# A change to a kernel

A Trainium2 kernel in raw Bass. Each change is traced through the code before it is run; then its result is given, and at the end why.

## The inputs

The reference program's inputs, by name, type and shape:

~~~text
x: float32 [1250, 1024]
src: int32 [20000]
dst: int32 [20000]
edge_weight: float32 [20000]
L0_gnn_qmask: float32 [50, 60, 2]
L0_gnn_W1: float32 [1024, 512]
L0_gnn_b1: float32 [512]
L0_gnn_gate_w: float32 [4, 1024, 1]
L0_gnn_gate_b: float32 [4, 1]
L1_gnn_bias: float32 [1024]
L2_gnn_W: float32 [1024, 1024]
L2_gnn_b: float32 [1024]
L3_gnn_W: float32 [1024, 1024]
L3_gnn_a: float32 [1, 2048]
~~~

## The kernel

This version passes the check below. Parts that the changes do not touch are left out, as marked.

~~~python
from contextlib import ExitStack
import concourse.bass as bass
from concourse import mybir
ALU = mybir.AluOpType
ACT = mybir.ActivationFunctionType
AX_X = mybir.AxisListType.X
F32 = mybir.dt.float32
F32R = mybir.dt.float32r
BF16 = mybir.dt.bfloat16
F16 = mybir.dt.float16
I32 = mybir.dt.int32
I16 = mybir.dt.int16
P = 128
D = 1024
HID = 512
GATES = 4
N = 1250
E = 20000
T = -(-N // P)
NP = T * P
# ... lines 21 to 23 left out
QW = P // WIN
WINDOWS = T * QW
CHUNKS = 5
# ... lines 27 to 31 left out
HT = T // 2
BANK = 512
GRP = 2
GROUPS = T // GRP
GC = GRP * P
# ... lines 37 to 39 left out
EPS_GAT = 1e-5
SLOPE = 0.1
KIB = 1024
def build_program(nc, x, src, dst, edge_weight, w1, b1, gate_w, gate_b, bias1, w2, b2, w3, att, out):
# ... lines 44 to 46 left out
    R_Y = base
    R_W = R_Y + 80 * KIB
    R_C = R_W + 64 * KIB
    R_X = R_C + T * NP * 2
    R_S = R_X + 32 * KIB
    places = [R_S]
    def at(name, shape, dtype, offset):
        return nc.alloc_sbuf_tensor_at(name, shape, dtype, offset=offset)
# ... lines 55 to 62 left out
    def sem(name):
        return ctx.enter_context(nc.semaphore(name))
    def sems(name, n):
        return [sem(f"{name}{i}") for i in range(n)]
    ps = ctx.enter_context(nc.psum_tensor("ps", [P, 8 * BANK], F32))
    x1_dram = nc.dram_tensor("x_after_0", (NP, D), F32).ap()
    x2_dram = nc.dram_tensor("x_after_1", (NP, D), F32).ap()
    x3_dram = nc.dram_tensor("x_after_2", (NP, D), F32).ap()
    count_dram = nc.dram_tensor("count_rows", (NP, NP), I16).ap()
    wt_dram = nc.dram_tensor("weight_rows", (NP, D), F32).ap()
    xin = [at(f"xin{b}", [P, D], F32, R_X + b * 4 * KIB) for b in range(2)]
    xres = [at(f"xres{b}", [P, D], F32, R_X + (8 + 4 * b) * KIB) for b in range(2)]
# ... lines 75 to 91 left out
    b1_all = at("b1_all", [P, HID], F32, R_Y + 60 * KIB)
    PIECE = HALF * 4
    piece = [R_X + 16 * KIB + n * PIECE for n in range(6)]
    piece += [R_Y + 66 * KIB + HT * P * 4 + n * PIECE for n in range(2 * SLOTS - 6)]
    assert piece[-1] + PIECE <= R_W
    mask = [at(f"mask{k}", [P, HALF], F32, piece[2 * k]) for k in range(SLOTS)]
    mask_lo = [at(f"mask_lo{k}", [P, HALF], F32R, piece[2 * k]) for k in range(SLOTS)]
    mask_hi = [at(f"mask_hi{k}", [P, HALF], F32R, piece[2 * k + 1]) for k in range(SLOTS)]
    y_all = at("y_all", [P, T, 2, D], F32R, R_Y + 64 * KIB)
    y_hi = [y_all[:, s, 0, :] for s in range(T)]
# ... lines 102 to 112 stand in the diff
    def build(name, shape, dtype):
        size = 4 if dtype in (F32, I32) else 2
        for n in shape[1:]:
            size *= n
# ... lines 117 to 119 left out
        return at(name, shape, dtype, offset)
    onehot = [[build(f"onehot{r}_{j}", [P, NP], BF16) for j in range(QW)] for r in range(2)]
# ... lines 122 to 135 left out
    ident = small("ident", [P, P], F32)
    ones = small("ones", [P, P], F32)
    ones_r = small("ones_r", [P, 2], F32R)
# ... lines 139 to 153 left out
    v = small("v", [P, T], F32)
    al = small("al", [P, T], F32)
    ar = small("ar", [P, T], F32)
    al_col = [small(f"al_col{b}", [P, 2], F32) for b in range(2)]
# ... lines 158 to 164 stand in the diff
    xin_landed = sems("xin_landed", 2)
    ln_chain = sem("ln_chain")
    var_ready = sem("var_ready")
    root_ready = sem("root_ready")
# ... lines 169 to 173 left out
    product_ready = sems("product_ready", 2)
    product_read = sems("product_read", 2)
# ... lines 176 to 181 left out
    class Dense:
        def __init__(self, n):
            self.n = n
        def pairs(self, i):
            return HT * self.n + i
        def tiles(self, t):
            return T * self.n + t
    dense = [Dense(n) for n in range(4)]
# ... lines 190 to 244 left out
    cnt_ready = sem("cnt_ready")
    cnt_used = sems("cnt_used", SLOTS)
    agg_ready = sem("agg_ready")
    agg_read = sem("agg_read")
    agg_chain = sem("agg_chain")
    agg_landed = sems("agg_landed", 2)
    agg_stored = sems("agg_stored", 2)
    b2_landed = sem("b2_landed")
    bias1_landed = sem("bias1_landed")
    att_landed = sem("att_landed")
# ... lines 255 to 262 stand in the diff
    exp_ready = sem("exp_ready")
    att_e_ready = sem("att_e_ready")
    att_hi_ready = sem("att_hi_ready")
    att_lo_ready = sem("att_lo_ready")
    att_used = sem("att_used")
    gat_ready = sem("gat_ready")
    gat_read = sem("gat_read")
    den_taken = sem("den_taken")
    elu_added = sem("elu_added")
    gat_pos_ready = sem("gat_pos_ready")
    gat_chain = sem("gat_chain")
    gat_neg_ready = sem("gat_neg_ready")
    gat_exp_ready = sem("gat_exp_ready")
    gat_landed = sems("gat_landed", 2)
    gat_added = sem("gat_added")
    gat_stored = sems("gat_stored", 2)
    al_copied = sem("al_copied")
    gb_chain = sem("gb_chain")
    block = ctx.enter_context(nc.Block())
    NHALF = [1, 2, 2, 2]
    W_RAW = [w1_raw, wt_raw, w_raw, w_raw]
    W_HI = [w1_hi, wt_hi, w_hi, w_hi]
# ... lines 285 to 291 stand in the diff
        for k in ks:
            if k % 2 == 0:
                act.wait_ge(w_landed[k // 2], 16 * (d.n + 1))
            nc.scalar.activation(W_HI[d.n][:, k, :], W_RAW[d.n][:, k, :], ACT.Copy).then_inc(w_hi_ready, 1)
# ... lines 296 to 300 left out
    def stats_dve(dve, d, i, b):
        t = 2 * i + b
        dve.wait_ge(xin_landed[b], 16 * d.pairs(i + 1))
        for half in range(2):
            nc.vector.bn_stats(stats[b][:, half, :], xin[b][:, half * 512:(half + 1) * 512]).then_inc(ln_chain, 1)
        settled(dve, ln_chain, LN_STEPS * d.tiles(t) + 2)
        nc.vector.bn_aggr(mv[b][:, :], stats[b][:, :, :].rearrange("p a s -> p (a s)")).then_inc(ln_chain, 1)
        dve.wait_ge(ln_chain, LN_STEPS * d.tiles(t) + 3)
        nc.vector.tensor_scalar(ln[b][:, 0:1], mv[b][:, 1:2], EPS_LN, None, ALU.add).then_inc(var_ready, 1)
    def scale_dve(dve, d, i, b):
        t = 2 * i + b
        ve, root, r0, q, c, scale = (ln[b][:, j:j + 1] for j in range(6))
        dve.wait_ge(root_ready, d.tiles(t + 1))
        nc.vector.reciprocal(r0, root).then_inc(ln_chain, 1)
        dve.wait_ge(ln_chain, LN_STEPS * d.tiles(t) + 4)
        nc.vector.scalar_tensor_tensor(q, r0, r0, ve, ALU.mult, ALU.mult).then_inc(ln_chain, 1)
        dve.wait_ge(ln_chain, LN_STEPS * d.tiles(t) + 5)
        nc.vector.tensor_scalar(c, q, -0.5, 1.5, ALU.mult, ALU.add).then_inc(ln_chain, 1)
        dve.wait_ge(ln_chain, LN_STEPS * d.tiles(t) + 6)
        nc.vector.tensor_tensor(scale, r0, c, ALU.mult).then_inc(ln_chain, 1)
        dve.wait_ge(ln_chain, LN_STEPS * d.tiles(t) + 7)
        nc.vector.tensor_scalar(q, mv[b][:, 0:1], scale, -1.0, ALU.mult, ALU.mult).then_inc(scale_ready, 1)
    def root_act(act, d, i, b):
        act.wait_ge(var_ready, d.tiles(2 * i + b + 1))
        nc.scalar.activation(ln[b][:, 1:2], ln[b][:, 0:1], ACT.Sqrt).then_inc(root_ready, 1)
    def h_act(act, d, i, b):
        act.wait_ge(scale_ready, d.tiles(2 * i + b + 1))
        nc.scalar.activation(xin[b][:, :], xin[b][:, :], ACT.Relu, bias=ln[b][:, 3:4],
                             scale=ln[b][:, 5:6]).then_inc(h_ready, 1)
    def transposed_act(act, d, i, b):
        t = 2 * i + b
        act.wait_ge(h_transposed[b], d.pairs(i + 1))
        nc.scalar.activation(hT_hi[b][:, :, :].rearrange("p k m -> p (k m)"), TRANSPOSED,
                             ACT.Copy).then_inc(hT_hi_ready, 1)
    def transposed_dve(dve, d, i, b):
        t = 2 * i + b
        dve.wait_ge(hT_hi_ready, d.tiles(t + 1))
# ... lines 338 to 340 left out
    def transpose_pe(pe, d, i, b):
        t = 2 * i + b
        pe.wait_ge(h_ready, d.tiles(t + 1))
        pe.wait_ge(hT_lo_ready, d.tiles(t))
        for k in range(KT):
            last = nc.tensor.transpose(TRANSPOSED[:, k * P:(k + 1) * P], xin[b][:, k * P:(k + 1) * P], ident[:, :])
        last.then_inc(h_transposed[b], 1)
    def product_pe(pe, d, i, b, first, transpose_next):
        t = 2 * i + b
        hi, lo = W_HI[d.n], W_LO[d.n]
        pe.wait_ge(hT_lo_ready, d.tiles(t + 1))
        pe.wait_ge(product_read[b], d.pairs(i))
        for k in range(KT):
            if k == KT // 2 and transpose_next is not None:
                transpose_next()
            if first:
                pe.wait_ge(w_lo_ready, KT * d.n + k + 1)
            for left, rights in ((hT_hi[b], (hi, lo)), (hT_lo[b], (hi,))):
                for half in range(NHALF[d.n]):
                    for right in rights:
                        last = nc.tensor.matmul(PRODUCT[b][:, half * BANK:(half + 1) * BANK], left[:, k, :],
                                                right[:, k, half * BANK:(half + 1) * BANK],
# ... lines 363 to 369 stand in the diff
            free(0)
        product_pe(pe, d, 0, 0, True, lambda: transpose_pe(pe, d, 0, 1))
        if free is not None:
            free(1)
        product_pe(pe, d, 0, 1, False, lambda: transpose_pe(pe, d, 1, 0))
        with pe.Fori(1, HT - 1) as i:
# ... lines 376 to 383 stand in the diff
            split_dve(dve, d, range(KT))
            stats_dve(dve, d, 0, 1)
            transposed_dve(dve, d, 0, 0)
            scale_dve(dve, d, 0, 1)
        with dve.Fori(0, HT - 1) as i:
            for b in range(2):
                stats_dve(dve, d, i + 1, b)
                transposed_dve(dve, d, i + b, 1 - b)
                scale_dve(dve, d, i + 1, b)
                finish(i, b)
        if nxt is not None:
            stats_dve(dve, nxt, 0, 0)
        transposed_dve(dve, d, HT - 1, 1)
        if nxt is not None:
            scale_dve(dve, nxt, 0, 0)
        finish(HT - 1, 0)
        if nxt is not None:
            split_dve(dve, nxt, range(KT))
# ... lines 402 to 409 stand in the diff
            split_act(act, d, range(KT))
            root_act(act, d, 0, 1)
            transposed_act(act, d, 0, 0)
            h_act(act, d, 0, 1)
        with act.Fori(0, HT - 1) as i:
            for b in range(2):
                root_act(act, d, i + 1, b)
                transposed_act(act, d, i + b, 1 - b)
                h_act(act, d, i + 1, b)
                finish(i, b)
        if nxt is not None:
            root_act(act, nxt, 0, 0)
        transposed_act(act, d, HT - 1, 1)
        if nxt is not None:
            h_act(act, nxt, 0, 0)
        finish(HT - 1, 0)
        if nxt is not None:
            act.wait_ge(half_added, T)
            split_act(act, nxt, range(KT))
# ... lines 429 to 434 stand in the diff
            eng.dma_start(W_RAW[d.n][:, 2 * q:2 * q + 2, :],
                          dram[2 * q * P:(2 * q + 2) * P, :].rearrange("(k p) n -> p k n", p=P)
                          ).then_inc(w_landed[q], 16)
    settles = sem("settles")
    def settled(eng, semaphore, value):
        eng.wait_ge(semaphore, value)
        eng.sem_inc(settles, 1)
    @block.sync
    def _(sp):
# ... lines 444 to 447 left out
        sp.dma_start(xin[0][:, :], x[0:P, :]).then_inc(xin_landed[0], 16)
        load_weights(sp, d, w1)
        sp.dma_start(xin[1][:, :], x[P:2 * P, :]).then_inc(xin_landed[1], 16)
        with sp.Fori(1, HT - 1) as i:
            for b in range(2):
                settled(sp, h_transposed[b], d.pairs(i))
                sp.dma_start(xin[b][:, :], x[rows(2 * i + b), :]).then_inc(xin_landed[b], 16)
        sp.wait_ge(h_transposed[0], d.pairs(HT - 1))
        sp.dma_start(xin[0][:, :], x[(T - 2) * P:(T - 1) * P, :]).then_inc(xin_landed[0], 16)
        sp.wait_ge(h_transposed[1], d.pairs(HT - 1))
        sp.dma_start(xin[1][0:N - (T - 1) * P, :], x[(T - 1) * P:N, :]).then_inc(xin_landed[1], 16)
        def load_edges(i, b):
            for j in range(QW):
                start = sp.value_load(starts[0:1, bass.ds(QW * (2 * i + b) + j, 1)], min_val=0, max_val=E - CAP)
                cols = slice(j * CHUNKS, (j + 1) * CHUNKS)
                for to, of in ((ends_raw[b][:, 0, cols], src), (ends_raw[b][:, 1, cols], dst), (ew[b][:, cols], edge_weight)):
                    sp.dma_start(to, of[bass.ds(start, CAP)].rearrange("(p c) -> p c", c=CHUNKS)).then_inc(ends_landed[b], 16)
# ... lines 465 to 467 left out
        for b in range(2):
            sp.wait_ge(product_read[b], d.pairs(HT))
# ... lines 470 to 500 left out
        def load_x1(i):
            for b in range(2):
# ... lines 503 to 505 left out
                sp.dma_start(xin[b][:, :], x1_dram[rows(2 * i + b), :]).then_inc(xin_landed[b], 16)
        for b in range(2):
            sp.wait_ge(h_transposed[b], d.pairs(0))
        load_x1(0)
        sp.dma_start(row_all[:, :], bias1.partition_broadcast(P)).then_inc(bias1_landed, 16)
# ... lines 511 to 516 left out
        with sp.Fori(0, HT) as i:
            for b in range(2):
                settled(sp, stored[b], 16 * dense[1].pairs(i + 1))
                settled(sp, h_transposed[b], d.pairs(i))
                sp.dma_start(xin[b][:, :], x2_dram[rows(2 * i + b), :]).then_inc(xin_landed[b], 16)
        sp.wait_ge(res_added, dense[1].tiles(T))
        sp.dma_start(row_all[:, :], b2.partition_broadcast(P)).then_inc(b2_landed, 16)
        for b in range(2):
            sp.wait_ge(product_ready[b], d.pairs(HT))
        load_weights(sp, dense[3], w3)
        d = dense[3]
        with sp.Fori(0, HT) as i:
            for b in range(2):
# ... lines 530 to 537 stand in the diff
                       allow_small_or_imprecise_dtypes=True).then_inc(iota_done, 1)
        nc.gpsimd.memset(ones[:, :], 1.0).then_inc(consts_done, 1)
        nc.gpsimd.memset(zeros[:, :], 0.0).then_inc(consts_done, 1)
        pool.wait_ge(consts_done, 1)
        nc.gpsimd.affine_select(out=ident[:, :], in_=ones[:, :], pattern=[[-1, P]], compare_op=ALU.is_equal, fill=0.0,
                                base=0, channel_multiplier=1).then_inc(consts_done, 1)
        d = dense[0]
        def first_half(i, b, n):
            if not isinstance(i, int) or i > 0:
                settled(pool, stored[b], 16 * d.pairs(i))
            pool.dma_start(xres[b][0:n, 0:HID], x[bass.ds((2 * i + b) * P, n), 0:HID]).then_inc(res_landed[b], 16)
            settled(pool, res_landed[b], 16 * d.pairs(i + 1))
            settled(pool, product_read[b], d.pairs(i + 1))
            nc.gpsimd.tensor_tensor(xres[b][:, 0:HID], xres[b][:, 0:HID], g[:, bass.ds(2 * i + b, 1), :].rearrange("p a n -> p (a n)"),
                                    ALU.add).then_inc(res_added, 1)
            settled(pool, res_added, d.tiles(2 * i + b + 1))
            pool.dma_start(x1_dram[rows(2 * i + b), 0:HID], xres[b][:, 0:HID]).then_inc(stored[b], 16)
# ... lines 555 to 614 left out
        half = [xres[c % 2][:, c // 2 * HID:(c // 2 + 1) * HID] for c in range(4)]
# ... lines 616 to 622 left out
        for t in range(T):
# ... lines 624 to 627 left out
            pool.dma_start(x1_dram[t * P:(t + 1) * P, HID:D], half[t % 4]).then_inc(half_stored[t % 2], 16)
# ... lines 629 to 632 left out
        def load1(i, b):
            pool.dma_start(xres[b][:, :], x1_dram[rows(2 * i + b), :]).then_inc(res_landed[b], 16)
        def store1(i, b):
            t = 2 * i + b
            settled(pool, product_read[b], d.pairs(i + 1))
            nc.gpsimd.tensor_tensor(xres[b][:, :], xres[b][:, :], row_all[:, :], ALU.add).then_inc(res_added, 1)
            settled(pool, res_added, d.tiles(t + 1))
            pool.dma_start(x2_dram[rows(t), :], xres[b][:, :]).then_inc(stored[b], 16)
# ... lines 641 to 651 left out
        def load2(i, b):
            pool.dma_start(xres[b][:, :], x2_dram[rows(2 * i + b), :]).then_inc(agg_landed[b], 16)
        def store2(i, b):
            settled(pool, agg_read, 2 * GRP + 2 * i + b + 1)
            pool.dma_start(x3_dram[rows(2 * i + b), :], xres[b][:, :]).then_inc(agg_stored[b], 16)
            settled(pool, agg_stored[b], 16 * (i + 1))
        load2(0, 0)
        load2(0, 1)
        with pool.Fori(0, HT - 1) as i:
            for b in range(2):
                store2(i, b)
                load2(i + 1, b)
# ... lines 664 to 684 stand in the diff
    BLOCKS = [(0, BANK), (BANK, 2 * BANK), (2 * BANK, NP)]
# ... lines 686 to 694 stand in the diff
    def _(act):
        dense_act(act, dense[0], lambda i, b: None)
        def take_rows(i, b, weights):
# ... lines 698 to 705 left out
            nc.scalar.activation(count_f[b][:, :], COUNTS, ACT.Copy,
                                 accum_out=deg[:, bass.ds(a, 1)]).then_inc(counts_copied, 1)
            if weights:
                act.wait_ge(onehot_used[ring], CHUNKS * i + use + 1)
                act.wait_ge(weights_stored[b], 16 * i)
                nc.scalar.activation(weight_row[b][:, :], WEIGHTS, ACT.Copy).then_inc(weights_copied, 1)
            act.wait_ge(count_transposed[b], i + 1)
            nc.scalar.activation(countT[:, :, bass.ds(a * P, P)], COUNT_T.rearrange("p (s n) -> p s n", n=P),
                                 ACT.Copy).then_inc(countT_ready, 1)
# ... lines 715 to 742 left out
        def g_split(t):
            nc.scalar.activation(g_hi[:, t, :], g[:, t, :], ACT.Identity,
                                 scale=dis[:, 0, t:t + 1]).then_inc(g_hi_ready, 1)
# ... lines 746 to 757 left out
        def half_act(q, r, h, split, last=False):
# ... lines 759 to 802 left out
        def y_act(d, i, b):
            t = 2 * i + b
            act.wait_ge(product_ready[b], d.pairs(i + 1))
            if d.n == 2:
                nc.scalar.activation(y_all[:, bass.ds(t, 1), 0, :].rearrange("p a n -> p (a n)"), PRODUCT[b], ACT.Identity,
                                     scale=dis[:, 1, bass.ds(t, 1)]).then_inc(y_hi_ready, 1)
            else:
                nc.scalar.activation(y_all[:, bass.ds(t, 1), 0, :].rearrange("p a n -> p (a n)"), PRODUCT[b],
                                     ACT.Copy).then_inc(y_hi_ready, 1)
        dense_act(act, dense[2], lambda i, b: y_act(dense[2], i, b))
        def counts_act(grp, s):
            act.wait_ge(cnt_used[s % SLOTS], 2 * grp + s // SLOTS)
            nc.scalar.activation(cnt2[s % SLOTS][:, :], countT[:, s, bass.ds(grp * GC, GC)],
                                 ACT.Copy).then_inc(cnt_ready, 1)
        for b in range(2):
            act.wait_ge(product_ready[b], dense[2].pairs(HT))
        act.wait_ge(loops_added, T)
        for grp in range(2):
# ... lines 821 to 823 left out
        with act.Fori(2, GROUPS - 1) as grp:
            for s in range(T):
                counts_act(grp, s)
        for s in range(T):
            counts_act(GROUPS - 1, s)
            if s == SLOTS - 1:
                for b in range(2):
# ... lines 831 to 879 stand in the diff
        dve.wait_ge(dst_landed, 16)
        nc.vector.tensor_copy(dst_f[0:EP, :], dst_raw[0:EP, :]).then_inc(below_chain, 1)
        dve.wait_ge(below_chain, 1)
        nc.vector.tensor_tensor(below[0:EP, :, :], dst_f[0:EP, :].unsqueeze(1).to_broadcast([EP, WINDOWS, EC]),
                                iota_f[0:EP, :].rearrange("p (w i) -> p w i", i=WIN)[:, :, 0:1].to_broadcast([EP, WINDOWS, EC]),
                                ALU.is_lt).then_inc(below_chain, 1)
        dve.wait_ge(below_chain, 2)
        nc.vector.tensor_reduce(below_n[0:EP, :], below[0:EP, :, :], AX_X, ALU.add).then_inc(below_chain, 1)
# ... lines 888 to 892 left out
        nc.vector.tensor_copy(ones_r[:, :], ones[:, 0:2]).then_inc(below_chain, 1)
        d0 = dense[0]
        def x1(i, b):
            dve.wait_ge(product_ready[b], d0.pairs(i + 1))
            nc.vector.tensor_tensor(g[:, bass.ds(2 * i + b, 1), :].rearrange("p a n -> p (a n)"), PRODUCT[b][:, 0:HID],
                                    b1_all[:, :], ALU.add).then_inc(product_read[b], 1)
# ... lines 899 to 1020 left out
        def half_dve(q, h, nxt, last=False):
# ... lines 1022 to 1076 left out
        for t in range(T):
            nc.vector.tensor_tensor(countT[:, t, t * P:(t + 1) * P], countT[:, t, t * P:(t + 1) * P], ident[:, :],
                                    ALU.add).then_inc(loops_added, 1)
        dense_dve(dve, d1, residual, dense[2])
        d2 = dense[2]
        def y_rest(i, b):
            t = 2 * i + b
            dve.wait_ge(y_hi_ready, t + 1)
            nc.vector.scalar_tensor_tensor(y_all[:, bass.ds(t, 1), 1, :].rearrange("p a n -> p (a n)"), PRODUCT[b], dis[:, 1, bass.ds(t, 1)],
                                           y_all[:, bass.ds(t, 1), 0, :].rearrange("p a n -> p (a n)").bitcast(F32),
                                           ALU.mult, ALU.subtract).then_inc(product_read[b], 1)
        dense_dve(dve, d2, y_rest)
        def gcn_out(grp, j):
# ... lines 1090 to 1095 left out
            nc.vector.scalar_tensor_tensor(sums, sums, dis[:, 1, t:t + 1], row_all[:, :], ALU.mult, ALU.add).then_inc(agg_chain, 1)
            dve.wait_ge(agg_chain, t + 1)
            dve.wait_ge(agg_landed[j], 16 * (grp + 1))
            nc.vector.scalar_tensor_tensor(xres[j][:, :], sums, 0.0, xres[j][:, :], ALU.max, ALU.add).then_inc(agg_read, 1)
        dve.wait_ge(b2_landed, 16)
        dve.sem_inc(agg_read, 2 * GRP)
        for grp in range(GROUPS):
            if grp == 2:
                split_dve(dve, dense[3], range(KT))
            if grp == GROUPS - 1:
# ... lines 1106 to 1108 left out
                transposed_dve(dve, dense[3], 0, 0)
            for j in range(GRP):
                gcn_out(grp, j)
        d3 = dense[3]
# ... lines 1113 to 1122 stand in the diff
                                    ALU.subtract).then_inc(product_read[b], 1)
# ... lines 1124 to 1139 stand in the diff
            nc.vector.tensor_scalar(att_e[s][:, :], al_all[:, bass.ds(grp * GC, GC)], ar[:, s:s + 1], None, ALU.add).then_inc(logit_ready, 1)
            dve.wait_ge(logit_ready, T * grp + s + 1)
            nc.vector.scalar_tensor_tensor(att_e[s][:, :], att_e[s][:, :], SLOPE, att_e[s][:, :], ALU.mult, ALU.max).then_inc(leaky_ready, 1)
        def att_of(grp, s):
            dve.wait_ge(exp_ready, T * grp + s + 1)
# ... lines 1145 to 1174 stand in the diff
                elif not last:
# ... lines 1176 to 1198 stand in the diff
        pe.wait_ge(below_chain, 3)
        nc.tensor.matmul(ps[0:1, 7 * BANK:7 * BANK + WINDOWS], ones[0:EP, 0:1], below_n[0:EP, :],
                         start=True, stop=True).then_inc(below_summed, 1)
        dense_pe(pe, dense[0])
        for b in range(2):
            pe.wait_ge(product_read[b], dense[0].pairs(HT))
# ... lines 1205 to 1243 left out
        with pe.If(whole == 0):
            pe.sem_inc(gen_used, 1)
            dsel = sel[0][:, :, :, :].rearrange("p k a i -> p k (a i)").rearrange("p k (c m) -> p k c m", m=P)
            with pe.Fori(0, T) as a:
# ... lines 1248 to 1251 left out
                with pe.Fori(0, GENERAL_CHUNKS) as c:
                    n = a * GENERAL_CHUNKS + c
                    pe.wait_ge(gen_ready, n + 1)
                    for q in range(CHUNKS):
                        right = onehot[q // QW][q % QW]
# ... lines 1257 to 1280 left out
        def half_pe(q, r, h):
            for s in range(T):
# ... lines 1283 to 1291 left out
                for dd in range(HT):
                    if s == 0:
                        pe.wait_ge(sum_read, HT * q - HT + dd + 1) if q_has_before(q) else None
                    cols = slice(dd * P, (dd + 1) * P)
# ... lines 1296 to 1301 left out
        def q_has_before(q):
            return not (isinstance(q, int) and q == 0)
# ... lines 1304 to 1312 left out
        dense_pe(pe, dense[1], dense[2], lambda b: pe.wait_ge(sum_read, T * GATES - 1 + b))
        dense_pe(pe, dense[2])
        def gcn_pe(grp, sums):
            for s in range(T):
# ... lines 1317 to 1319 left out
                pe.wait_ge(product_read[s % 2], dense[2].pairs(s // 2 + 1))
                pe.wait_ge(cnt_ready, T * grp + s + 1)
                for j in range(GRP):
                    if s == 0:
                        pe.wait_ge(agg_read, GRP * grp + j + 1)
                        pe.wait_ge(product_read[0], dense[2].pairs(HT))
                    left = cnt2[k][:, j * P:(j + 1) * P]
                    for n in range(2):
                        out_n = sums[j][:, n * BANK:(n + 1) * BANK]
                        nc.tensor.matmul(out_n, left, y_hi[s][:, n * BANK:(n + 1) * BANK], start=(s == 0), stop=False)
                        last = nc.tensor.matmul(out_n, left, y_lo[s][:, n * BANK:(n + 1) * BANK], start=False, stop=(s == T - 1))
                    if s == T - 1 and j == 0:
                        last.then_inc(agg_ready, 1)
                last.then_inc(cnt_used[k], 1)
        with pe.Fori(0, GROUPS // 2) as i:
# ... lines 1335 to 1369 stand in the diff
def kernel(**inputs):
    import numpy as np
    import concourse.bacc as bacc
# ... lines 1373 to 1383 left out
~~~

## The check

Each version is built for the chip and then run in the instruction-level simulator with its race detector on. The run must end, and the outputs must be finite and agree with the reference within bounds. A version can fail by a data race, a semaphore race, a deadlock, NaN or inf, wrong values, a read of memory that it has not written, or a refusal by the build. The simulator fills memory that was never written with NaN and refuses most reads of bytes that still belong to an earlier tile. The race detector takes semaphore waits and drains, with what follows from them, as order. Queue order serves between TensorE's matmuls and transposes, except in the row-tile case below; on another engine it does not order a compute instruction's write after an earlier compute instruction's read, whatever the distance. It also counts as data races, when nothing orders them, two engines on one PSUM bank and 32-partition quadrant, reads included; two matmuls from different row tiles of one tiling mode into one bank and quadrant; and two Pool instructions in which different Q7 cores both read or both write the same 16 partitions, the cores being counted from each operand's start partition. A wait on an engine's compute instruction covers its earlier compute instructions. Most reads of SBUF or PSUM bytes last written under another tensor's name are refused, padding included.

## Change 1, to the kernel above

~~~diff
--- before.py
+++ after.py
@@ -102,11 +102,15 @@
     y_lo = [y_all[:, s, 1, :] for s in range(T)]
     cnt2 = [at(f"cnt2_{k}", [P, GC], F32R, R_X + 24 * KIB + k * GC * 4) for k in range(SLOTS)]
     att_all = at("att_all", [P, 2 * D], F32, R_X + 8 * KIB)
-    att_e = [at(f"att_e{s}", [P, GC], F32, R_Y + 2 * KIB * s) for s in range(T)]
-    att_lo = [at(f"att_lo{s}", [P, GC], F32R, R_Y + 2 * KIB * s) for s in range(T)]
-    att_hi = [at(f"att_hi{s}", [P, GC], F32R, R_Y + 2 * KIB * s + KIB) for s in range(T)]
-    al_all = at("al_all", [P, NP], F32, R_Y + 24 * KIB)
-    elu_neg = [at(f"elu_neg{j}", [P, D], F32, R_X + (16 + 4 * j) * KIB) for j in range(GRP)]
+    slot = [R_X + 16 * KIB + 2 * KIB * s if s < 4 else R_Y + 2 * KIB * s for s in range(T)]
+    att_e = [at(f"att_e{s}", [P, GC], F32, slot[s]) for s in range(T)]
+    att_lo = [at(f"att_lo{s}", [P, GC], F32R, slot[s]) for s in range(T)]
+    att_hi = [at(f"att_hi{s}", [P, GC], F32R, slot[s] + KIB) for s in range(T)]
+    al_all = at("al_all", [P, NP], F32, R_X)
+    e_part = at("e_part", [P, GC], F32, R_X + 5 * KIB)
+    e_sum = at("e_sum", [P, GC], F32, R_X + 6 * KIB)
+    gat_sums = [at(f"gat_sums{j}", [P, D], F32, R_Y + (32 + 4 * j) * KIB) for j in range(GRP)]
+    elu_neg = [at(f"elu_neg{j}", [P, D], F32, R_Y + (40 + 4 * j) * KIB) for j in range(GRP)]
     countT = at("countT", [P, T, NP], I16, R_C)
     count = at("count", [P, T, NP], I16, R_C)
     o = [R_W]
@@ -158,7 +162,6 @@
     rden = small("rden", [P, GRP, 2], F32)
     row_all = small("row_all", [P, D], F32)
     gb_col = small("gb_col", [P, 1], F32)
-    al_diag = [at(f"al_diag{b}", [P, P], F32, R_Y + 32 * KIB + b * P * 4) for b in range(2)]
     consts_landed = sem("consts_landed")
     iota_done = sem("iota_done")
     consts_done = sem("consts_done")
@@ -255,8 +258,8 @@
     count_landed = sem("count_landed")
     al_chain = sem("al_chain")
     al_ready = sem("al_ready")
-    al_diag_ready = sem("al_diag_ready")
-    al_diag_used = sem("al_diag_used")
+    al_spread = sem("al_spread")
+    e_summed = sem("e_summed")
     al_all_ready = sem("al_all_ready")
     logit_ready = sem("logit_ready")
     leaky_ready = sem("leaky_ready")
@@ -285,7 +288,6 @@
     W_LO = [w1_lo, wt_lo, w_lo, w_lo]
     TRANSPOSED = ps[:, 6 * BANK:8 * BANK]
     PRODUCT = [ps[:, (2 + 2 * b) * BANK:(4 + 2 * b) * BANK] for b in range(2)]
-    SCRATCH = ps[:, 0:2 * BANK]
     def rows(t):
         return bass.ds(t * P, P)
     def split_act(act, d, ks):
@@ -363,7 +365,7 @@
                                                 start=(k == 0 and left is hT_hi[b] and right is hi),
                                                 stop=(k == KT - 1 and left is hT_lo[b]))
         last.then_inc(product_ready[b], 1)
-    def dense_pe(pe, d, nxt=None, free=None):
+    def dense_pe(pe, d, nxt=None, free=None, late=None):
         if d.n == 0:
             transpose_pe(pe, d, 0, 0)
         if free is not None:
@@ -376,8 +378,8 @@
             product_pe(pe, d, i, 0, False, lambda: transpose_pe(pe, d, i, 1))
             product_pe(pe, d, i, 1, False, lambda: transpose_pe(pe, d, i + 1, 0))
         product_pe(pe, d, HT - 1, 0, False, lambda: transpose_pe(pe, d, HT - 1, 1))
-        product_pe(pe, d, HT - 1, 1, False, None if nxt is None else lambda: transpose_pe(pe, nxt, 0, 0))
-    def dense_dve(dve, d, finish, nxt=None):
+        product_pe(pe, d, HT - 1, 1, False, late if nxt is None else lambda: transpose_pe(pe, nxt, 0, 0))
+    def dense_dve(dve, d, finish, nxt=None, late=None):
         if d.n == 0:
             stats_dve(dve, d, 0, 0)
             scale_dve(dve, d, 0, 0)
@@ -402,8 +404,10 @@
             stats_dve(dve, nxt, 0, 1)
             transposed_dve(dve, nxt, 0, 0)
             scale_dve(dve, nxt, 0, 1)
+        if late is not None:
+            late()
         finish(HT - 1, 1)
-    def dense_act(act, d, finish, nxt=None):
+    def dense_act(act, d, finish, nxt=None, late=None):
         if d.n == 0:
             root_act(act, d, 0, 0)
             h_act(act, d, 0, 0)
@@ -429,6 +433,8 @@
             root_act(act, nxt, 0, 1)
             transposed_act(act, nxt, 0, 0)
             h_act(act, nxt, 0, 1)
+        if late is not None:
+            late()
         finish(HT - 1, 1)
     def load_weights(eng, d, dram):
         for q in range(4):
@@ -530,8 +536,28 @@
                 settled(sp, agg_stored[b], 16 * (i + 1))
                 settled(sp, h_transposed[b], d.pairs(i))
                 sp.dma_start(xin[b][:, :], x3_dram[rows(2 * i + b), :]).then_inc(xin_landed[b], 16)
-        sp.wait_ge(cnt_ready, T * GROUPS)
-        sp.dma_start(count[:, :, :], count_dram.rearrange("(t p) s -> p t s", p=P)).then_inc(count_landed, 16)
+            sp.wait_ge(cnt_ready, T * GROUPS)
+            sp.dma_start(count[:, bass.ds(2 * i, 2), :], count_dram[bass.ds(2 * i * P, 2 * P), :].rearrange("(t p) s -> p t s", p=P)
+                         ).then_inc(count_landed, 16)
+        def load3(i, b):
+            sp.dma_start(xres[b][:, :], x3_dram[rows(2 * i + b), :]).then_inc(gat_landed[b], 16)
+        def store3(i, b):
+            settled(sp, gat_added, 2 * i + b + 1)
+            sp.dma_start(out[rows(2 * i + b), :], xres[b][:, :]).then_inc(gat_stored[b], 16)
+            settled(sp, gat_stored[b], 16 * (i + 1))
+        sp.wait_ge(al_ready, T)
+        load3(0, 0)
+        load3(0, 1)
+        with sp.Fori(0, HT - 1) as i:
+            for b in range(2):
+                store3(i, b)
+                load3(i + 1, b)
+        store3(HT - 1, 0)
+        for half in range(2):
+            sp.wait_ge(gat_added, T + half)
+            cols = slice(half * HID, (half + 1) * HID)
+            sp.dma_start(out[(T - 1) * P:N, cols], xres[1][0:N - (T - 1) * P, cols]).then_inc(gat_stored[1], 16)
+        sp.wait_ge(gat_stored[1], 16 * (HT + 1))
     @block.gpsimd
     def _(pool):
         nc.gpsimd.iota(iota_f[:, :], [[1, NP]], base=0, channel_multiplier=0,
@@ -664,21 +690,24 @@
         store2(HT - 1, 0)
         store2(HT - 1, 1)
         pool.dma_start(att_all[:, :], att.rearrange("a n -> (a n)").partition_broadcast(P)).then_inc(att_landed, 16)
-        pool.wait_ge(al_ready, T)
-        def load3(i, b):
-            pool.dma_start(xres[b][:, :], x3_dram[rows(2 * i + b), :]).then_inc(gat_landed[b], 16)
-        def store3(i, b, n):
-            settled(pool, gat_added, 2 * i + b + 1)
-            pool.dma_start(out[bass.ds((2 * i + b) * P, n), :], xres[b][0:n, :]).then_inc(gat_stored[b], 16)
-            settled(pool, gat_stored[b], 16 * (i + 1))
-        load3(0, 0)
-        load3(0, 1)
-        with pool.Fori(0, HT - 1) as i:
-            for b in range(2):
-                store3(i, b, P)
-                load3(i + 1, b)
-        store3(HT - 1, 0, P)
-        store3(HT - 1, 1, N - (T - 1) * P)
+        def sum_e(grp, s, first):
+            n = T * grp + s
+            settled(pool, att_e_ready, n + 1)
+            if not first or s > 0:
+                settled(pool, e_summed, n)
+            if s == 0:
+                nc.gpsimd.tensor_copy(e_part[:, :], att_e[s][:, :]).then_inc(e_summed, 1)
+            elif s < T - 1:
+                nc.gpsimd.tensor_tensor(e_part[:, :], e_part[:, :], att_e[s][:, :], ALU.add).then_inc(e_summed, 1)
+            else:
+                if not first:
+                    settled(pool, gat_ready, GRP * grp)
+                nc.gpsimd.tensor_tensor(e_sum[:, :], e_part[:, :], att_e[s][:, :], ALU.add).then_inc(e_summed, 1)
+        for s in range(T):
+            sum_e(0, s, True)
+        with pool.Fori(1, GROUPS) as grp:
+            for s in range(T):
+                sum_e(grp, s, False)
     COUNTS = ps[:, 0:NP]
     WEIGHTS = ps[:, 3 * BANK:3 * BANK + D]
     COUNT_T = ps[:, 5 * BANK:5 * BANK + NP]
@@ -686,9 +715,10 @@
     SUMS = [ps[:, k * BANK:(k + 1) * BANK] for k in range(HT)]
     U_ALL = ps[:, HT * BANK:HT * BANK + HALF]
     AGG2 = [[ps[:, (4 * c + 2 * j) * BANK:(4 * c + 2 * j + 2) * BANK] for j in range(GRP)] for c in range(2)]
+    AL_FIRST = T - 2
+    EARLY = 2
     AGG = [ps[:, 2 * j * BANK:(2 * j + 2) * BANK] for j in range(GRP)]
     DEN = [ps[:, (4 + j) * BANK:(4 + j) * BANK + 2] for j in range(GRP)]
-    AL_ALL = ps[:, 5 * BANK:5 * BANK + NP]
     def use_of(m):
         return m % 2, m // 2
     @block.scalar
@@ -831,49 +861,53 @@
                     root_act(act, dense[3], 0, b)
                     h_act(act, dense[3], 0, b)
         transposed_act(act, dense[3], 0, 0)
-        dense_act(act, dense[3], lambda i, b: y_act(dense[3], i, b))
-        act.wait_ge(al_diag_used, T)
-        for b in range(2):
-            act.wait_ge(product_ready[b], dense[3].pairs(HT))
-        nc.scalar.activation(al_all[:, :], AL_ALL, ACT.Copy).then_inc(al_all_ready, 1)
         def exps(grp, s):
             act.wait_ge(leaky_ready, T * grp + s + 1)
             nc.scalar.activation(att_e[s][:, :], att_e[s][:, :], ACT.Exp, scale=-1.0).then_inc(exp_ready, 1)
         def att_hi_of(grp, s):
             act.wait_ge(att_e_ready, T * grp + s + 1)
             nc.scalar.activation(att_hi[s][:, :], att_e[s][:, :], ACT.Copy).then_inc(att_hi_ready, 1)
-        def gat_take(grp, j):
-            if j == 0:
-                act.wait_ge(gat_ready, grp + 1)
-            else:
-                act.wait_ge(att_used, T * grp + T)
-            nc.scalar.activation(rden[:, j, 0:1], DEN[j][:, 0:1], ACT.Copy).then_inc(den_taken, 1)
-            nc.scalar.activation(xin[j][:, :], AGG[j], ACT.Copy).then_inc(gat_read, 1)
-        def elu_act(grp, j):
-            act.wait_ge(gat_neg_ready, GRP * grp + j + 1)
-            nc.scalar.activation(elu_neg[j][:, :], elu_neg[j][:, :], ACT.Exp).then_inc(gat_exp_ready, 1)
-            nc.scalar.activation(xin[j][:, :], xin[j][:, :], ACT.Relu, scale=rden[:, j, 1:2]).then_inc(gat_pos_ready, 1)
-        def attention_act(grp, first, last):
-            for s in range(T):
+        ALL = slice(0, D)
+        def gat_take(m, j, cols=ALL, first=True):
+            act.wait_ge(gat_ready, m + 1)
+            if first:
+                nc.scalar.activation(rden[:, j, 0:1], DEN[j][:, 0:1], ACT.Copy).then_inc(den_taken, 1)
+            nc.scalar.activation(gat_sums[j][:, cols], AGG[j][:, cols], ACT.Copy).then_inc(gat_read, 1)
+        def elu_act(m, j, cols=ALL):
+            act.wait_ge(gat_neg_ready, m + 1)
+            nc.scalar.activation(elu_neg[j][:, cols], elu_neg[j][:, cols], ACT.Exp).then_inc(gat_exp_ready, 1)
+            nc.scalar.activation(gat_sums[j][:, cols], gat_sums[j][:, cols], ACT.Relu,
+                                 scale=rden[:, j, 1:2]).then_inc(gat_pos_ready, 1)
+        def attention_act(grp, steps, first, last):
+            for s in steps:
                 if s < T - 1:
                     exps(grp, s + 1)
                 elif not last:
                     exps(grp + 1, 0)
                 att_hi_of(grp, s)
                 if not first and s == 2:
-                    gat_take(grp - 1, 0)
-                    gat_take(grp - 1, 1)
+                    for j in range(GRP):
+                        gat_take(GRP * (grp - 1) + j, j)
                 if not first and s in (5, 6):
-                    elu_act(grp - 1, s - 5)
-        exps(0, 0)
-        attention_act(0, True, False)
+                    elu_act(GRP * (grp - 1) + s - 5, s - 5)
+        def attention_start():
+            act.wait_ge(al_spread, 1)
+            nc.scalar.activation(al_all[:, 0:AL_FIRST * P], TRANSPOSED, ACT.Copy).then_inc(al_all_ready, 1)
+            exps(0, 0)
+            attention_act(0, range(EARLY), True, False)
+        dense_act(act, dense[3], lambda i, b: y_act(dense[3], i, b), late=attention_start)
+        attention_act(0, range(EARLY, T), True, False)
+        act.wait_ge(al_spread, 2)
+        nc.scalar.activation(al_all[:, AL_FIRST * P:NP], TRANSPOSED[:, 0:NP - AL_FIRST * P], ACT.Copy).then_inc(al_all_ready, 1)
         with act.Fori(1, GROUPS - 1) as grp:
-            attention_act(grp, False, False)
-        attention_act(GROUPS - 1, False, True)
-        for j in range(GRP):
-            gat_take(GROUPS - 1, j)
-        for j in range(GRP):
-            elu_act(GROUPS - 1, j)
+            attention_act(grp, range(T), False, False)
+        attention_act(GROUPS - 1, range(T), False, True)
+        gat_take(T - 2, 0)
+        elu_act(T - 2, 0)
+        for half in range(2):
+            cols = slice(half * HID, (half + 1) * HID)
+            gat_take(T - 1 + half, 1, cols, half == 0)
+            elu_act(T - 1 + half, 1, cols)
     @block.vector
     def _(dve):
         dve.wait_ge(iota_done, 1)
@@ -1113,10 +1147,10 @@
         def scores(i, b):
             t = 2 * i + b
             dve.wait_ge(y_hi_ready, T + t + 1)
-            nc.vector.tensor_tensor_reduce(SCRATCH, PRODUCT[b], att_all[:, 0:D], 1.0, 0.0, ALU.mult, ALU.add,
+            nc.vector.tensor_tensor_reduce(row_all[:, :], PRODUCT[b], att_all[:, 0:D], 1.0, 0.0, ALU.mult, ALU.add,
                                            al_col[b][:, 0:1]).then_inc(al_chain, 1)
             dve.wait_ge(al_chain, 2 * t + 1)
-            nc.vector.tensor_tensor_reduce(SCRATCH, PRODUCT[b], att_all[:, D:2 * D], 1.0, 0.0, ALU.mult, ALU.add,
+            nc.vector.tensor_tensor_reduce(row_all[:, :], PRODUCT[b], att_all[:, D:2 * D], 1.0, 0.0, ALU.mult, ALU.add,
                                            al_col[b][:, 1:2]).then_inc(al_chain, 1)
             nc.vector.tensor_tensor(y_all[:, bass.ds(t, 1), 1, :].rearrange("p a n -> p (a n)"), PRODUCT[b],
                                     y_all[:, bass.ds(t, 1), 0, :].rearrange("p a n -> p (a n)").bitcast(F32),
@@ -1124,16 +1158,6 @@
             dve.wait_ge(al_chain, 2 * t + 2)
             nc.vector.tensor_copy(al[:, bass.ds(t, 1)], al_col[b][:, 0:1]).then_inc(al_copied, 1)
             nc.vector.tensor_copy(ar[:, bass.ds(t, 1)], al_col[b][:, 1:2]).then_inc(al_ready, 1)
-        dve.wait_ge(att_landed, 16)
-        dense_dve(dve, d3, scores)
-        dve.wait_ge(al_copied, T)
-        dve.wait_ge(al_ready, T)
-        for b in range(2):
-            dve.wait_ge(product_ready[b], d3.pairs(HT))
-        for t in range(T):
-            if t >= 2:
-                dve.wait_ge(al_diag_used, t - 1)
-            nc.vector.tensor_scalar(al_diag[t % 2][:, :], ident[:, :], al[:, t:t + 1], None, ALU.mult).then_inc(al_diag_ready, 1)
         def logits(grp, s):
             if not isinstance(grp, int) or grp > 0:
                 dve.wait_ge(att_used, T * (grp - 1) + s + 1)
@@ -1145,30 +1169,35 @@
             nc.vector.tensor_tensor(att_e[s][:, :], att_e[s][:, :], count[:, s, bass.ds(grp * GC, GC)], ALU.mult).then_inc(att_e_ready, 1)
         def att_rest(grp, s):
             dve.wait_ge(att_hi_ready, T * grp + s + 1)
+            dve.wait_ge(e_summed, T * grp + s + 1)
             nc.vector.tensor_tensor(att_lo[s][:, :], att_e[s][:, :], att_hi[s][:, :].bitcast(F32), ALU.subtract).then_inc(att_lo_ready, 1)
         GAT_STEPS = 2
-        def elu_start(grp, j):
-            t = GRP * grp + j
-            dve.wait_ge(den_taken, t + 1)
-            nc.vector.tensor_scalar(rden[:, j, 0:1], rden[:, j, 0:1], EPS_GAT, None, ALU.add).then_inc(gat_chain, 1)
-            dve.wait_ge(gat_chain, GAT_STEPS * t + 1)
-            nc.vector.reciprocal(rden[:, j, 1:2], rden[:, j, 0:1]).then_inc(gat_chain, 1)
-            dve.wait_ge(gat_chain, GAT_STEPS * t + 2)
-            dve.wait_ge(gat_read, t + 1)
-            nc.vector.tensor_scalar(elu_neg[j][:, :], xin[j][:, :], rden[:, j, 1:2], 0.0, ALU.mult, ALU.min).then_inc(gat_neg_ready, 1)
-        def elu_end(grp, j):
-            t = GRP * grp + j
+        ALL = slice(0, D)
+        def elu_start(m, j, cols=ALL, first=True):
+            if first:
+                dve.wait_ge(den_taken, m + 1)
+                nc.vector.tensor_scalar(rden[:, j, 0:1], rden[:, j, 0:1], EPS_GAT, None, ALU.add).then_inc(gat_chain, 1)
+                dve.wait_ge(gat_chain, GAT_STEPS * m + 1)
+                nc.vector.reciprocal(rden[:, j, 1:2], rden[:, j, 0:1]).then_inc(gat_chain, 1)
+                dve.wait_ge(gat_chain, GAT_STEPS * m + 2)
+            dve.wait_ge(gat_read, m + 1)
+            nc.vector.tensor_scalar(elu_neg[j][:, cols], gat_sums[j][:, cols], rden[:, j, 1:2], 0.0, ALU.mult, ALU.min
+                                    ).then_inc(gat_neg_ready, 1)
+        def elu_end(m, grp, j, cols=ALL):
             dve.wait_ge(gat_landed[j], 16 * (grp + 1))
-            dve.wait_ge(gat_exp_ready, t + 1)
-            nc.vector.scalar_tensor_tensor(elu_neg[j][:, :], elu_neg[j][:, :], -1.0, xres[j][:, :], ALU.add, ALU.add).then_inc(elu_added, 1)
-            dve.wait_ge(elu_added, t + 1)
-            dve.wait_ge(gat_pos_ready, t + 1)
-            nc.vector.tensor_tensor(xres[j][:, :], elu_neg[j][:, :], xin[j][:, :], ALU.add).then_inc(gat_added, 1)
-        def attention_dve(grp, first, last):
-            for s in range(T):
+            dve.wait_ge(gat_exp_ready, m + 1)
+            nc.vector.scalar_tensor_tensor(elu_neg[j][:, cols], elu_neg[j][:, cols], -1.0, xres[j][:, cols], ALU.add, ALU.add
+                                           ).then_inc(elu_added, 1)
+            dve.wait_ge(elu_added, m + 1)
+            dve.wait_ge(gat_pos_ready, m + 1)
+            nc.vector.tensor_tensor(xres[j][:, cols], elu_neg[j][:, cols], gat_sums[j][:, cols], ALU.add).then_inc(gat_added, 1)
+        def attention_dve(grp, steps, first, last):
+            for s in steps:
                 if s < T - 2:
                     logits(grp, s + 2)
                 elif not last:
+                    if s == T - 2:
+                        dve.wait_ge(al_all_ready, 2)
                     logits(grp + 1, s + 2 - T)
                 if s < T - 1:
                     att_of(grp, s + 1)
@@ -1176,23 +1205,31 @@
                     att_of(grp + 1, 0)
                 att_rest(grp, s)
                 if not first and s == 4:
-                    elu_start(grp - 1, 0)
-                    elu_start(grp - 1, 1)
+                    for j in range(GRP):
+                        elu_start(GRP * (grp - 1) + j, j)
                 if not first and s in (7, 8):
-                    elu_end(grp - 1, s - 7)
-        dve.wait_ge(count_landed, 16)
-        dve.wait_ge(al_all_ready, 1)
-        logits(0, 0)
-        logits(0, 1)
-        att_of(0, 0)
-        attention_dve(0, True, False)
+                    elu_end(GRP * (grp - 1) + s - 7, grp - 1, s - 7)
+        def attention_start():
+            dve.wait_ge(al_ready, AL_FIRST)
+            dve.wait_ge(count_landed, 16 * HT)
+            dve.wait_ge(al_all_ready, 1)
+            logits(0, 0)
+            logits(0, 1)
+            att_of(0, 0)
+            attention_dve(0, range(EARLY), True, False)
+        dve.wait_ge(att_landed, 16)
+        dense_dve(dve, d3, scores, late=attention_start)
+        dve.wait_ge(al_ready, T)
+        attention_dve(0, range(EARLY, T), True, False)
         with dve.Fori(1, GROUPS - 1) as grp:
-            attention_dve(grp, False, False)
-        attention_dve(GROUPS - 1, False, True)
-        for j in range(GRP):
-            elu_start(GROUPS - 1, j)
-        for j in range(GRP):
-            elu_end(GROUPS - 1, j)
+            attention_dve(grp, range(T), False, False)
+        attention_dve(GROUPS - 1, range(T), False, True)
+        elu_start(T - 2, 0)
+        elu_end(T - 2, GROUPS - 1, 0)
+        for half in range(2):
+            cols = slice(half * HID, (half + 1) * HID)
+            elu_start(T - 1 + half, 1, cols, half == 0)
+            elu_end(T - 1 + half, GROUPS - 1, 1, cols)
     @block.tensor
     def _(pe):
         pe.wait_ge(consts_done, 3)
@@ -1335,35 +1372,54 @@
             gcn_pe(2 * i, AGG2[0])
             gcn_pe(2 * i + 1, AGG2[1])
         gcn_pe(GROUPS - 1, AGG2[0])
-        dense_pe(pe, dense[3], free=lambda b: pe.wait_ge(agg_read, 2 * GRP + T))
-        for b in range(2):
-            pe.wait_ge(product_read[b], dense[3].pairs(HT))
-        for t in range(T):
-            pe.wait_ge(al_diag_ready, t + 1)
-            nc.tensor.matmul(AL_ALL[:, t * P:(t + 1) * P], ones[:, :], al_diag[t % 2][:, :], start=True, stop=True).then_inc(al_diag_used, 1)
-        def gat_pe(grp):
+        def spread_al(tiles):
+            pe.wait_ge(al_copied, tiles[-1] + 1)
+            for t in tiles:
+                last = nc.tensor.matmul(TRANSPOSED[:, (t - tiles[0]) * P:(t - tiles[0] + 1) * P],
+                                        al[:, t:t + 1].to_broadcast([P, P]), ident[:, :], start=True, stop=True)
+            last.then_inc(al_spread, 1)
+        dense_pe(pe, dense[3], free=lambda b: pe.wait_ge(agg_read, 2 * GRP + T), late=lambda: spread_al(range(AL_FIRST)))
+        def gat_step(s, j, ns):
+            cols = slice(j * P, (j + 1) * P)
+            for left, rights in ((att_hi[s][:, cols], (y_hi[s], y_lo[s])), (att_lo[s][:, cols], (y_hi[s],))):
+                for n in ns:
+                    for right in rights:
+                        last = nc.tensor.matmul(AGG[j][:, n * BANK:(n + 1) * BANK], left, right[:, n * BANK:(n + 1) * BANK],
+                                                start=(s == 0 and len(rights) == 2 and right is y_hi[s]),
+                                                stop=(s == T - 1 and len(rights) == 1))
+            return last
+        def row_sums(j):
+            return nc.tensor.matmul(DEN[j], e_sum[:, j * P:(j + 1) * P], ones[:, 0:2], start=True, stop=True)
+        def gat_pe(grp, first):
             for s in range(T):
+                if first:
+                    pe.wait_ge(product_read[s % 2], dense[3].pairs(s // 2 + 1))
+                    if s == HT:
+                        pe.wait_ge(al_all_ready, 1)
+                        spread_al(range(AL_FIRST, T))
                 pe.wait_ge(att_lo_ready, T * grp + s + 1)
                 for j in range(GRP):
-                    if s == 0:
-                        pe.wait_ge(gat_read, GRP * grp - GRP + j + 1) if q_has_before(grp) else None
-                    hi, lo = att_hi[s][:, j * P:(j + 1) * P], att_lo[s][:, j * P:(j + 1) * P]
-                    nc.tensor.matmul(DEN[j], hi, ones_r[:, :], start=(s == 0), stop=False)
-                    for n in range(2):
-                        cols = slice(n * BANK, (n + 1) * BANK)
-                        nc.tensor.matmul(AGG[j][:, cols], hi, y_hi[s][:, cols], start=(s == 0), stop=False)
-                        nc.tensor.matmul(AGG[j][:, cols], hi, y_lo[s][:, cols], start=False, stop=False)
-                    nc.tensor.matmul(DEN[j], lo, ones_r[:, :], start=False, stop=(s == T - 1))
-                    for n in range(2):
-                        cols = slice(n * BANK, (n + 1) * BANK)
-                        last = nc.tensor.matmul(AGG[j][:, cols], lo, y_hi[s][:, cols], start=False, stop=(s == T - 1))
-                    if s == T - 1 and j == 0:
-                        last.then_inc(gat_ready, 1)
-                last.then_inc(att_used, 1)
-        pe.wait_ge(al_all_ready, 1)
-        gat_pe(0)
-        with pe.Fori(1, GROUPS) as grp:
-            gat_pe(grp)
+                    if s == 0 and not first:
+                        pe.wait_ge(gat_read, GRP * grp - GRP + j + 1)
+                    last = gat_step(s, j, range(2))
+                    if j == GRP - 1:
+                        last.then_inc(att_used, 1)
+                    if s == T - 1:
+                        row_sums(j).then_inc(gat_ready, 1)
+        gat_pe(0, True)
+        with pe.Fori(1, GROUPS - 1) as grp:
+            gat_pe(grp, False)
+        for s in range(T):
+            pe.wait_ge(att_lo_ready, T * (GROUPS - 1) + s + 1)
+            if s == 0:
+                pe.wait_ge(gat_read, T - GRP)
+            gat_step(s, 0, range(2))
+        row_sums(0).then_inc(gat_ready, 1)
+        row_sums(1)
+        for n in range(2):
+            for s in range(T):
+                last = gat_step(s, 1, [n])
+            last.then_inc(gat_ready, 1)
     ctx.close()
 _INS = ["x", "src", "dst", "edge_weight", "L0_gnn_W1", "L0_gnn_b1", "L0_gnn_gate_w", "L0_gnn_gate_b", "L1_gnn_bias",
         "L2_gnn_W", "L2_gnn_b", "L3_gnn_W", "L3_gnn_a"]
~~~

### Trace

1. The diff, hunk by hunk.
 - SBUF: `slot` puts att_e/lo/hi for s=0..3 at R_X+16..24 KiB and s=4..9 at R_Y+8..20 KiB. al_all moves to R_X+0..5, e_part to R_X+5, e_sum to R_X+6, gat_sums to R_Y+32..40, elu_neg to R_Y+40..48.
 - al_diag and its semaphores go; al_spread and e_summed come. SCRATCH goes.
 - dense_pe/dve/act gain `late`, run before the last finish or inside the last product.
 - SP: count loads split by i on count_landed; load3/store3 move here from Pool.
 - Pool: sum_e builds e_part and e_sum.
 - ACT: attention_start, a split al_all copy, gat_take/elu_act by columns.
 - DVE: scores write row_all; attention_start; elu by columns; a new wait on al_all_ready 2.
 - PE: spread_al into banks 6-7; gat_step/row_sums; the last group is split.

2. Constants: T=10, HT=5, NP=1280, GROUPS=5, GC=256, AL_FIRST=8, EARLY=2.

3. Do the new R_X places collide with live data? xin[0] is R_X+0..4 and xin[1] is 4..8. The first al_all copy covers 4 KiB, exactly xin[0], after al_spread 1. PE issues spread_al in the middle of product 9, after the transposes of tiles 8 and 9, which read xin. The Trainium skill states that matmuls start and complete in program order, so this closes. e_part is first written after att_e_ready 1, which follows scores(8) on DVE; that waits for product 8, which holds tile 9's transposes. Closed by `product_pe(pe, d, HT - 1, 0, False, lambda: transpose_pe(pe, d, HT - 1, 1))`.

4. Slots 0..3 are written by logits(0,0..3) while product 9 may still run. The place of hT_hi/hT_lo is left out, so this cannot be settled from printed lines. Slots from 4 on lie in R_Y and are written by logits(0,4), after scores(9), hence after product 9.

5. spread_al's operands: fp32 `al[:, t:t+1].to_broadcast([P, P])` against ident gives out[m,n] = al[n,t], in SBUF to PSUM form. al is covered by al_copied 8, met by scores(7). TRANSPOSED is free: product 9 waited for hT_lo_ready of tile 9. The second spread, at s=5, waits al_all_ready 1, so ACT's read of bank 6 is over.

6. PSUM of the attention: AGG[1] is banks 2-3 = PRODUCT[0]. gat_pe s=0 waits only product_read[0] ≥ 16, but att_lo_ready 1 comes from DVE after scores(8), which also waited for y_act(8). DEN is banks 4-5 = PRODUCT[1]; it is written at s=9 after product_read[1] ≥ 20. Both close.

7. Pool: sum_e(1,0) waits e_summed 10; e_sum of group 1 waits gat_ready 2, both row_sums of group 0. att_lo overwrites att_e only after `dve.wait_ge(e_summed, T * grp + s + 1)`. Operands are SBUF fp32, legal on Pool. Closed.

8. SP: cnt_ready 50 is waited in trip i=0, after both tile loads of that trip, and the counts need no later tile load. count_landed reaches 80 = 16*HT, a full total. load3 follows al_ready 10, so att_all (over xres) has been read. gat_added runs 1..8, then 9, 10, 11; gat_stored[1] ends at 64+32=96 = 16*(HT+1). Closed.

9. row_all as reduce output: gcn_out's read is waited through agg_chain, and successive writes through al_chain 2t+1 and 2t+2. Closed.

10. Early handshake of ACT and DVE. DVE: logits(0,0), (0,1), att_of(0,0); s=0: logits(0,2), att_of(0,1), att_rest(0,0); s=1: logits(0,3), att_of(0,2), att_rest(0,1). ACT: copy, exps(0,0); exps(0,1), att_hi(0,0); exps(0,2), att_hi(0,1). Each exps(0,s+1) needs leaky s+2, already issued by DVE. Then y_act(9) and scores(9) follow on both. No cycle here.

11. The rest of group 0, trip s=8 and s=9. Does the second al_all copy come before it is needed? DVE at s=8: 8 < T-2 is false and last is False, so it runs
 `if s == T - 2: dve.wait_ge(al_all_ready, 2)` and then `logits(grp + 1, s + 2 - T)` = logits(1,0). This happens already in group 0, though group 1 reads only columns 256..512, which the first copy filled.
 ACT in `attention_act(0, range(EARLY, T), True, False)`: s=8 does exps(0,9) and att_hi_of(0,8). At s=9, s < T-1 is false and last is False, so it runs `exps(grp + 1, 0)` = exps(1,0), which waits `leaky_ready, T * grp + s + 1` = 11.

12. Who can bring leaky_ready to 11? logits increments it once per call. Group 0's ten calls give 10; the eleventh is logits(1,0), behind the wait for al_all_ready 2. Who brings al_all_ready to 2? Its only printed increments are the two ACT copies: the first in attention_start, the second after
 `attention_act(0, range(EARLY, T), True, False)` and `act.wait_ge(al_spread, 2)`. ACT's stream is strict FIFO, so the second copy cannot run before exps(1,0) passes.
 So ACT holds at leaky_ready 11 with 10 present, and DVE holds at al_all_ready 2 with 1 present. Each waits for the other.

13. Does PE or Pool break it? al_spread reaches 2 at PE's s=5, but ACT never reaches its wait for it. PE passes s=7 and then waits att_lo_ready 9, which DVE's s=8 would give after the blocked wait. SP waits gat_added 1. Pool waits att_e_ready 11 at most. None increments al_all_ready or leaky_ready.

14. Weighing. The cycle of step 12 depends on no timing and occurs in the first attention group. A race before it would need hT to lie in slots 0..3 at b=1 (step 4, unseen); cnt2 at R_X+24 KiB beside an early tile-0 transpose makes b=0 at 16..24 KiB more likely, whose product 8 is done by then. The forecast is a deadlock between ACT and DVE at the end of group 0.

Verdict before the run: it deadlocks (chance of passing: 3 in 100).

### Result

The version deadlocked.

~~~text
DeadlockException: Deadlock detected!
simulate(): machine quiescent with 32 timeline(s) still parked — deadlock:
  core 0 I-1531: parked on SemWait { wait: SyncWait { sync_type: semaphore, id: 221, ant_name: Some("att_e_ready"), wait_mode: sem_ge_imm, wait_value: Some(10), wait_reg: None }, receive_overhead_ns: 8 }
  core 0 I-2578: parked on SemWait { wait: SyncWait { sync_type: semaphore, id: 219, ant_name: Some("leaky_ready"), wait_mode: sem_ge_imm, wait_value: Some(11), wait_reg: None }, receive_overhead_ns: 8 }
  core 0 I-4505: parked on SemWait { wait: SyncWait { sync_type: semaphore, id: 217, ant_name: Some("al_all_ready"), wait_mode: sem_ge_imm, wait_value: Some(2), wait_reg: None }, receive_overhead_ns: 11 }
  core 0 I-798: parked on SemWait { wait: SyncWait { sync_type: semaphore, id: 235, ant_name: Some("gat_added"), wait_mode: sem_ge_reg, wait_value: None, wait_reg: Some("SP_tmp_795") }, receive_overhead_ns: 0 }
  core 0 I-8784: parked on SemWait { wait: SyncWait { sync_type: semaphore, id: 223, ant_name: Some("att_lo_ready"), wait_mode: sem_ge_imm, wait_value: Some(9), wait_reg: None }, receive_overhead_ns: 29 }
[cut]
~~~

## Trying a fix

Steps 11 to 13 found this cycle: ACT parked at leaky_ready 11, DVE at al_all_ready 2, PE at att_lo_ready 9, Pool at att_e_ready 10. Columns from 1024 are first read by logits(4, 0), so DVE's wait belongs after group 0.

~~~diff
--- before.py
+++ after.py
@@ -1197,6 +1197,4 @@
                     logits(grp, s + 2)
                 elif not last:
-                    if s == T - 2:
-                        dve.wait_ge(al_all_ready, 2)
                     logits(grp + 1, s + 2 - T)
                 if s < T - 1:
@@ -1222,4 +1220,5 @@
         dve.wait_ge(al_ready, T)
         attention_dve(0, range(EARLY, T), True, False)
+        dve.wait_ge(al_all_ready, 2)
         with dve.Fori(1, GROUPS - 1) as grp:
             attention_dve(grp, range(T), False, False)
~~~

DVE now issues logits(1, 0), so leaky_ready reaches 11 and ACT finishes group 0. PE gives al_spread 2 at s=5, and the copy releases DVE before group 1. Reads by logits(1, 0) and logits(1, 1) cover columns 256 to 511, apart from the copy's 1024 to 1279. No count changes. The main risk is a fault in later groups or the split last group that the deadlock hid; their printed counts agree. Chance of passing: 87 in 100.

The patched version passed the check.

The pass confirms that moving DVE's wait behind group 0 opens the cycle, and shows no second fault in the simulator; the patched version was not run on a chip. It cures the fault: both copies and the early start stay, and the wait still precedes `logits(4, 0)`. It holds the rest of DVE's group 1 for the second copy, earlier than the data needs. Issuing that copy once on ACT before group 0's look-ahead `exps(1, 0)` would be another place. The two hunks were not tested apart. The try credits steps 11 to 13 with Pool's wait for 10; that value comes from the message, since step 13 gave only an upper bound of 11.

## Why change 1 failed

The deciding rule is in the code: a wait may not precede, on its own queue, work that the provider of the awaited increment needs first. The Trainium skill's PSUM page calls the ScalarE and VectorE queues strict FIFO, so a chip would hang too. Before the change one copy filled all of `al_all` ahead of `exps(0, 0)`, and DVE waited for it once, before `logits(0, 0)`, so no look-ahead step stood between the copy and that wait.

The trace in hindsight. Steps 11 and 12 decided it, and the message bears them out. Step 13's bound for Pool, "att_e_ready 11 at most", is loose: `att_of(0, 9)` sits behind the blocked DVE wait, so nine increments exist and Pool parks at 10. Its `att_lo_ready` 9 matches the message, which names `gat_added` too but keeps that wait's value in a register, so the 1 rests on the code.

Step 4's doubt, and the b = 0 remark in step 14, rest on the left-out placement of hT. The patched version keeps the same slots and passes, so the simulator finds no fault there. The closures in steps 3 and 5 to 9, and step 10's finding of no early cycle, are likewise consistent with that pass.

To carry over. When a pipelined loop on two engines runs one step into the next group, and a one-off copy is placed after the first group's loop, check that no wait for that copy in the partner's first group precedes what the loop's last look-ahead step needs. The same check serves any wait: follow the awaited increment back through everything its queue must pass first, and see that none of it needs work placed behind the wait.
